# A change to a kernel

A Trainium2 kernel in raw Bass. Each change is traced through the code before it is run; then its result is given, and at the end why.

## The inputs

The reference program's inputs, by name, type and shape:

~~~text
x: float32 [16, 128, 128]
ctx_1024: float32 [16, 128, 128]
L0_xattn_igate_w: float32 [8, 384]
L0_xattn_igate_b: float32 [8]
L0_xattn_fgate_w: float32 [8, 384]
L0_xattn_fgate_b: float32 [8]
L0_xattn_ln_scale: float32 [128]
L0_ffn_k0: bool [256, 512]
L0_ffn_k1: bool [512, 512]
L0_ffn_k2: bool [512, 128]
L0_ffn_s0: float32 []
L0_ffn_s1: float32 []
L0_ffn_s2: float32 []
~~~

## The kernel

This version passes the check below. Parts that the changes do not touch are left out, as marked.

~~~python
from contextlib import ExitStack
import concourse.bass as bass
from concourse import mybir
F32 = mybir.dt.float32
F16 = mybir.dt.float16
BF16 = mybir.dt.bfloat16
U8 = mybir.dt.uint8
ALU = mybir.AluOpType
ACT = mybir.ActivationFunctionType
B, S, D = 16, 128, 128
NH = 8
DH = D // NH
GB = 4
# ... lines 14 to 25 stand in the diff
TOK = FG * S
XR = 3 * GB
# ... lines 28 to 34 stand in the diff
W0_SCALE = 2.0 ** -4
W1_SCALE = 2.0 ** -9
# ... lines 37 to 42 stand in the diff
    return tuple([(i, m) for i, m in part if 0 <= i < NF] for part in (early, late))
SUMS = [at for n in range(SLOTS) for part in ffn_of_slot(n) for at in part]
# ... lines 45 to 49 left out
def xattn_ffn(nc, x, ctx_in, igate_w, igate_b, fgate_w, fgate_b, ln_scale, k0, k1, k2, s0, s1, s2, running_max, out):
    with ExitStack() as stack:
        def sb(name, shape, dt=F32):
            return stack.enter_context(nc.sbuf_tensor(name, shape, dt))
        def ps(name, shape, dt=F32):
            return stack.enter_context(nc.psum_tensor(name, shape, dt))
        def sem(name):
            return stack.enter_context(nc.semaphore(name))
        ident = sb("ident", [128, 128])
        ident16 = sb("ident16", [128, 128], F16)
# ... lines 60 to 62 left out
        bias_in = sb("bias_in", [NH, 2])
# ... lines 64 to 71 stand in the diff
        k0_in = sb("k0_in", [128, 2, F], U8)
# ... lines 73 to 101 stand in the diff
        oT = sb("oT", [128, 2, 2, S])
# ... lines 103 to 114 left out
        x2T = sb("x2T", [128, 2, 2, TOK], F16)
# ... lines 116 to 125 stand in the diff
        x_loaded = [sem(f"x_loaded{g}") for g in range(NG)]
        gatew_loaded = sem("gatew_loaded")
        ffnw_loaded = sem("ffnw_loaded")
# ... lines 129 to 131 left out
        ident_ready = sem("ident_ready")
# ... lines 133 to 139 stand in the diff
        ffns_ready = sem("ffns_ready")
        w02_ready = sem("w02_ready")
        w1_ready = sem("w1_ready")
        q_stats = sem("q_stats")
        q_rstd = sem("q_rstd")
        xn_ready = sem("xn_ready")
        vals_ready = sem("vals_ready")
# ... lines 147 to 153 stand in the diff
        max_ready = sem("max_ready")
        m_ready = sem("m_ready")
        a_turned = sem("a_turned")
        a_ready = sem("a_ready")
# ... lines 158 to 169 stand in the diff
        oT_ready = sem("oT_ready")
        o_turned = sem("o_turned")
        o_read = sem("o_read")
# ... lines 173 to 191 left out
        def group_rows(dram, g):
# ... lines 193 to 206 stand in the diff
        def store(sp, f):
            sp.wait_ge(out_ready, f + 1)
# ... lines 209 to 212 left out
        def _(sp):
            def load_x(g):
                sp.dma_start(xs[:, GB * g:GB * (g + 1)], group_rows(x, g)).then_inc(x_loaded[g], 16)
            def load_ctx(g):
                sp.dma_start(cs_in[:, GB * g:GB * (g + 1)], group_rows(ctx_in, g)).then_inc(ctx_loaded[g], 16)
            for half in range(2):
                part = slice(2 * half, 2 * half + 2)
                sp.dma_start(xs[:, part], x[part].rearrange("b s d -> s b d")).then_inc(x0_loaded[half], 16)
            for n, bias in enumerate((igate_b, fgate_b)):
# ... lines 222 to 330 stand in the diff
                        h = 4 * half + i
                        last = pe.matmul(pO[32 * i:32 * i + VW, half], vals[:, n // GB % 2, n % GB, h],
                                         cmat[:, n % 2, h], start=True, stop=True)
                last.then_inc(pv_ready, 1)
            def turn_o(n):
                pe.wait_ge(oT_ready, n + 1)
                for half in range(2):
                    last = pe.transpose(pO[:, 2 + half], oT[:, n % 2, half], ident[:, :])
                last.then_inc(o_turned, 1)
# ... lines 340 to 346 stand in the diff
                pe.wait_ge(x2_low, n + 1)
                for part in range(2):
                    last = pe.transpose(x2_turns[:, f % 2, part, S * j:S * (j + 1)], x2p[:, n % 2, part], ident16[:, :])
# ... lines 350 to 355 stand in the diff
                        pe.wait_ge(out_ready, f_before + 1)
# ... lines 357 to 370 left out
                for u in range(FU):
# ... lines 372 to 380 left out
                    else:
                        pe.wait_ge(w1_ready, FT)
                        for k in range(FT):
                            if u == 0 and k % FU == 0:
                                pe.wait_ge(ffn_low, hidden_to(f, k // FU))
                            for part in range(2):
                                last = pe.matmul(bank[:, u], w1[:, k, columns], h1[:, k, part],
                                                 start=(k == 0 and part == 0), stop=(k == FT - 1 and part == 1))
# ... lines 389 to 395 stand in the diff
            for part in range(3):
                last = pe.transpose(pF[0][0:D, 0, 2 * NH * part:2 * NH * (part + 1)], gate_rows[:, D * part:D * (part + 1)],
                                    ident[0:2 * NH, 0:2 * NH])
# ... lines 399 to 459 stand in the diff
            def step(ins):
                own[0] += 1
                ins.then_inc(act_own, 1)
                act.wait_ge(act_own, own[0])
# ... lines 464 to 478 stand in the diff
                act.wait_ge(ffns_ready, 1)
                act.wait_ge(ffnw_loaded, 16 * 3)
# ... lines 481 to 515 stand in the diff
                               maxb[:, g % 2, j].rearrange("p h s -> p (h s)"), ACT.Exp, scale=-1.0).then_inc(exp_ready, 1)
            def take_o(n):
                act.wait_ge(pv_ready, n + 1)
                if n >= 2:
                    act.wait_ge(o_turned, n - 1)
                act.copy(oT[:, n % 2], pO[:, 0:2]).then_inc(oT_ready, 1)
# ... lines 522 to 533 left out
            def take_x2T(f):
                act.wait_ge(x2_turned, FG * (f + 1))
                if f >= 2:
                    act.wait_ge(ffn_sums, sums_to(f - 2, LAST // 2 - 1))
                act.copy(x2T[:, f % 2], x2_turns[:, f % 2]).then_inc(x2T_ready, 1)
            def high(f, m):
                if m == LAST:
                    return
                act.wait_ge(ffn_sums, sums_to(f, m))
                act.activation(hidden(f, m, 0), ffn_place(f, m), ACT.Relu).then_inc(ffn_high, 1)
            act.preload_act_table_set("natural_log_exp_and_others")
            act.dma_start(cs_in[:, 0:GB], group_rows(ctx_in, 0)).then_inc(ctx_loaded[0], 16)
            act.dma_start(gate_rows[0:NH, :], igate_w).then_inc(gatew_loaded, 16)
            act.dma_start(gate_rows[NH:2 * NH, :], fgate_w).then_inc(gatew_loaded, 16)
# ... lines 548 to 594 stand in the diff
            def mark(ins):
                own[0] += 1
                ins.then_inc(dve_own, 1)
                return own[0]
            def step(ins):
                dve.wait_ge(dve_own, mark(ins))
            def q_statistics(n):
                if n >= B:
                    return None
                if n < GB:
# ... lines 605 to 618 stand in the diff
                    after = q_statistics(n + 1) if n + 1 < first + count else None
                    q_moments(n, at)
                    at = after
            def norm_q(n):
                if n >= B:
# ... lines 624 to 633 stand in the diff
                    norm_q(n)
            def gate_scans(g):
                dve.wait_ge(f_ln_ready, g + 1)
                dve.wait_ge(f_neg_ready, g + 1)
                dve.wait_ge(gates_ready, 2 * g + 2)
                if g >= 1:
                    dve.wait_ge(m_ready, g)
                step(dve.tensor_tensor_scan(cumf[:, :], f_neg[:, :], f_ln[:, :], 0.0, ALU.add, ALU.add))
                if g >= 1:
                    dve.wait_ge(am_turned, g)
# ... lines 644 to 673 stand in the diff
            def normalizer_1(n):
# ... lines 675 to 681 stand in the diff
                return mark(dve.scalar_tensor_tensor(out=den[:, n % 2], in0=by_head(n)[:, :, ONE], scalar=EPS,
# ... lines 683 to 725 left out
            def low(f, m):
                if m == LAST:
# ... lines 728 to 730 left out
                    dve.scalar_tensor_tensor(out=outb[:, f % 2].rearrange("p j d -> p (j d)"), in0=ffn_place(f, m)[:, 0],
                                             scalar=s_work[:, 7:8],
                                             in1=x1[:, FG * f % XR:FG * f % XR + FG].rearrange("p j d -> p (j d)"),
                                             op0=ALU.mult, op1=ALU.add).then_inc(out_ready, 1)
                    return
# ... lines 736 to 744 stand in the diff
            q_span(0, 2)
# ... lines 746 to 753 left out
            norm_q(3)
# ... lines 755 to 773 stand in the diff
                behind_2 = 0 <= n - 2 < B
                for f, m in before:
                    low(f, m)
# ... lines 777 to 792 stand in the diff
                    at = normalizer_2(n - 1, at)
# ... lines 794 to 798 left out
                    x_moments(n - 2, x_at)
# ... lines 800 to 806 stand in the diff
                    low(f, m)
# ... lines 808 to 814 stand in the diff
            def step(ins):
                own[0] += 1
                ins.then_inc(pool_own, 1)
                pool.wait_ge(pool_own, own[0])
# ... lines 819 to 828 stand in the diff
            def take_values(n):
                if n >= B:
                    return
                g, j = divmod(n, GB)
                if j == 0:
                    pool.wait_ge(ctx_loaded[g], 16)
# ... lines 835 to 852 stand in the diff
                e = n % 2
# ... lines 854 to 875 left out
            def ffn_scalars():
# ... lines 877 to 882 left out
                step(pool.tensor_scalar(s_work[:, 6:7], s_work[:, 1:2], -W1_SCALE, None, ALU.mult))
# ... lines 884 to 908 stand in the diff
            pool.affine_select(out=never[:, :], in_=never[:, :], compare_op=ALU.is_ge, fill=NEVER, base=0,
                               pattern=[[1, S]], channel_multiplier=-1).then_inc(never_ready, 1)
# ... lines 911 to 932 stand in the diff
        'L0_xattn_ln_scale', 'L0_ffn_k0', 'L0_ffn_k1', 'L0_ffn_k2', 'L0_ffn_s0', 'L0_ffn_s1', 'L0_ffn_s2']
# ... lines 934 to 943 left out
    running_max = nc.dram_tensor("running_max", [NG, 128, S], F32, kind="Internal").ap()
# ... lines 945 to 948 left out
~~~

## The check

Each version is built for the chip and then run in the instruction-level simulator with its race detector on. The run must end, and the outputs must be finite and agree with the reference within bounds. A version can fail by a data race, a semaphore race, a deadlock, NaN or inf, wrong values, a read of memory that it has not written, or a refusal by the build. The simulator fills memory that was never written with NaN and refuses most reads of bytes that still belong to an earlier tile.

## Change 1, to the kernel above

~~~diff
--- before.py
+++ after.py
@@ -14,12 +14,12 @@
 NG = B // GB
 FG = 2
 NF = B // FG
-FFN_LAG = 5
+FFN_LAG = 4
 SLOTS = B + FFN_LAG + 2
 F = 512
 FT = F // 128
 FU = 2
-FB = 3
+FB = 2
 LAST = 2 * FT // FU
 VW = 32
 ONE = DH
@@ -28,7 +28,8 @@
 LN_EPS = 1e-5
 EPS = 1e-6
 LOWEST = -3.0e38
-DIRECT = GB
+DIRECT = 2
+LEAD = 3
 NEVER = 1e30
 QK_SCALE = 1.0 / DH ** 0.5
 X2_SCALE = 2.0 ** 12
@@ -37,6 +38,8 @@
 OUT_SCALE = 8.0 / (X2_SCALE * W0_SCALE * W1_SCALE)
 def spread_to(n):
     return sum(i >= DIRECT for i in range(n % (2 * GB), n + 1, 2 * GB))
+C_TURN, X_TURN = (2, 4, 6, 8), (3, 5, 7, 9)
+C_OUT, X_OUT = (2, 3, 5, 7), (2, 4, 6, 8)
 def ffn_of_slot(n):
     f, r = divmod(n - FFN_LAG, FG)
     early, late = (([(f - 1, 3)], [(f, 0), (f, 1)]), ([(f - 1, LAST)], [(f, 2)]))[r]
@@ -64,8 +67,8 @@
         gate_b = sb("gate_b", [128, 3])
         lns = sb("lns", [128, D])
         never = sb("never", [128, S], BF16)
-        head_parts = sb("head_parts", [128, 2, NH // 2])
-        head_rows = sb("head_rows", [128, NH // 2])
+        head_parts = sb("head_parts", [128, NH // 2])
+        head_rows = sb("head_rows", [128, 2])
         minus_half = sb("minus_half", [128, 2])
         s_in = sb("s_in", [128, 3])
         s_work = sb("s_work", [128, 8])
@@ -73,29 +76,29 @@
         k1_in = sb("k1_in", [128, FT, F], U8)
         k2_in = sb("k2_in", [128, FT, D], U8)
         w0 = sb("w0", [128, F], F16)
-        w0_less = sb("w0_less", [128, F], F16)
         w1 = sb("w1", [128, FT, F], F16)
         w2 = sb("w2", [128, FT, D], F16)
         xs = sb("xs", [128, B, D])
         cs_in = sb("cs_in", [128, B, D])
         vals = sb("vals", [128, 2, GB, NH, VW])
-        xn = sb("xn", [128, 2 * GB, D])
-        st_q = sb("st_q", [128, 2 * GB, 6])
-        mv_q = sb("mv_q", [128, 2 * GB, 2])
-        ve_q = sb("ve_q", [128, 2 * GB])
-        rs_q = sb("rs_q", [128, 2 * GB])
-        qcT = sb("qcT", [128, 2, GB, 2, S])
-        q_heads = sb("q_heads", [128, 2, GB, NH // 2, S])
+        xn = sb("xn", [128, B, D])
+        st_q = sb("st_q", [128, B, 6])
+        mv_q = sb("mv_q", [128, B, 2])
+        ve_q = sb("ve_q", [128, B])
+        rs_q = sb("rs_q", [128, B])
+        qcT = sb("qcT", [128, B, 2, S])
+        q_heads = sb("q_heads", [128, B, 2, S])
         f_neg = sb("f_neg", [128, S])
         f_abs = sb("f_abs", [128, S])
         f_exp = sb("f_exp", [128, S])
         f_ln = sb("f_ln", [128, S])
         cumf = sb("cumf", [128, S])
         a_row = sb("a_row", [128, S])
-        max_row = sb("max_row", [128, 2, S])
+        max_row = sb("max_row", [128, NG, S])
         m_row = sb("m_row", [128, S])
-        aT = sb("aT", [128, 2, GB, VW])
-        em = sb("em", [128, 2, GB, VW])
+        a_first = sb("a_first", [128, DIRECT, VW])
+        aT = sb("aT", [128, NG, GB, VW])
+        em = sb("em", [128, NG, GB, VW])
         maxb = sb("maxb", [128, 2, GB, NH, S])
         dmat = sb("dmat", [128, 2, NH, S])
         cmat = sb("cmat", [128, 2, NH, S])
@@ -116,10 +119,9 @@
         h1 = sb("h1", [128, FT, 2, TOK], F16)
         h2 = sb("h2", [128, FT, 2, TOK], F16)
         outb = sb("outb", [128, 2, FG, D])
-        pG = ps("pG", [128, 4, S])
-        pS = ps("pS", [128, NH, S])
+        pS = ps("pS", [128, NH // 2, 4 * S])
         pO = ps("pO", [128, 4, S])
-        pX = ps("pX", [128, NH // 2, S])
+        pX = ps("pX", [128, 4, S])
         pF = [ps(f"pF{i}", [128, 2, TOK], F32) for i in range(FB)]
         ctx_loaded = [sem(f"ctx_loaded{g}") for g in range(NG)]
         x0_loaded = [sem(f"x0_loaded{i}") for i in range(2)]
@@ -133,7 +135,6 @@
         never_ready = sem("never_ready")
         head_rows_ready = sem("head_rows_ready")
         consts_ready = sem("consts_ready")
-        q_heads_cleared = [sem(f"q_heads_cleared{p}") for p in range(2)]
         cleared = sem("cleared")
         gatew_turned = sem("gatew_turned")
         gatew_ready = sem("gatew_ready")
@@ -147,7 +148,7 @@
         turned = sem("turned")
         turned_out = sem("turned_out")
         q0_out = sem("q0_out")
-        q0_spread = sem("q0_spread")
+        heads_ready = sem("heads_ready")
         gates_ready = sem("gates_ready")
         f_neg_ready = sem("f_neg_ready")
         f_ln_ready = sem("f_ln_ready")
@@ -158,12 +159,12 @@
         a_taken = sem("a_taken")
         am_turned = sem("am_turned")
         am_ready = sem("am_ready")
-        max_stored = sem("max_stored")
+        max_stored = [sem(f"max_stored{g}") for g in range(NG)]
         max_spread = [[sem(f"max_spread{p}{j}") for j in range(GB)] for p in range(2)]
-        heads_spread = [sem(f"heads_spread{p}") for p in range(2)]
         scores_ready = sem("scores_ready")
         exp_ready = sem("exp_ready")
         direct_spread = sem("direct_spread")
+        direct_read = sem("direct_read")
         placed = sem("placed")
         c_ready = sem("c_ready")
         pv_ready = sem("pv_ready")
@@ -193,14 +194,19 @@
             return dram[GB * g:GB * (g + 1)].rearrange("b s d -> s b d")
         def ffn_place(f, m):
             return pF[SUMS.index((f, m)) % FB][:, :]
-        def direct_place(i, half):
-            if i % 2 == 1 and half == 1:
-                return pX[:, :]
-            bank = pF[2 if i % 2 else half]
-            return bank[:, :].rearrange("p a (h s) -> p (a h) s", s=S)
+        def pf_rows(bank):
+            return pF[bank][:, :].rearrange("p a (h s) -> p (a h) s", s=S)
+        def direct_place(half):
+            return pf_rows(half)
+        def scores_place(r):
+            return pS[:, r, 0:2 * S]
+        def ctx_place(g):
+            return pS[:, (0, 3)[g]].rearrange("p (j s) -> p j s", s=S) if g < 2 else pf_rows(0)
+        def gate_place(g, n):
+            return pS[:, 1 + n, 0:S] if g == 0 else pX[:, n] if g == 1 else pf_rows(1)[:, n]
+        def am_place(g, n):
+            return pX[:, n] if g == 0 else pX[:, 2 + n] if g == 1 else pf_rows(1)[:, 2 + n]
         x2_turns = pX[:, :].rearrange("p h s -> p (h s)").bitcast(F16).rearrange("p (f r t) -> p f r t", f=2, r=2)
-        def gate_place(g, n):
-            return pX[:, 0] if g == 0 and n == 0 else pG[:, n]
         def hidden(f, m, part):
             tile = FU * m % FT
             return (h1 if m < LAST // 2 else h2)[:, tile:tile + FU, part]
@@ -222,109 +228,94 @@
                 sp.dma_start(bias_in[:, n:n + 1], bias.rearrange("(h a) -> h a", a=1)).then_inc(gatew_loaded, 16)
             load_x(1)
             load_ctx(1)
+            load_x(2)
+            load_ctx(2)
+            load_x(3)
+            load_ctx(3)
             for k_dram, k_in in ((k0, k0_in), (k1, k1_in), (k2, k2_in)):
                 sp.dma_start(k_in[:, :, :], k_dram.rearrange("(c p) n -> p c n", p=128)).then_inc(ffnw_loaded, 16)
-            def spread_heads(g):
-                sp.wait_ge(q_heads_cleared[g % 2], 1)
-                if g == 0:
-                    sp.wait_ge(turned_out, 1)
-                    sp.wait_ge(q0_out, 1)
-                else:
-                    sp.wait_ge(turned_out, 2 * (g + 1))
-                if g >= 2:
-                    sp.wait_ge(scores_ready, GB * (g - 1))
-                first = 1 if g == 0 else 0
-                for h in range(NH):
-                    sp.dma_start(q_heads[DH * h:DH * (h + 1), g % 2, first:, h % 4],
-                                 qcT[DH * h:DH * (h + 1), g % 2, first:, 0]).then_inc(heads_spread[g % 2], 16)
-            def store_max(g):
+            for g in range(NG):
                 sp.wait_ge(max_ready, g + 1)
-                sp.dma_start(running_max[g], max_row[:, g % 2, :]).then_inc(max_stored, 16)
-            spread_heads(0)
-            load_x(2)
-            load_x(3)
-            load_ctx(2)
-            load_ctx(3)
-            for g in range(1, NG):
-                spread_heads(g)
-                store_max(g)
+                sp.dma_start(running_max[g], max_row[:, g]).then_inc(max_stored[g], 16)
             for f in range(NF):
                 store(sp, f)
             for p in range(2):
                 sp.wait_ge(out_stored[p], 16 * (NF // 2))
         @block.tensor
         def _(pe):
-            def turn_ctx(g, place):
+            def turn_ctx(g):
+                pe.wait_ge(ctx_loaded[g], 16)
+                if g == 2:
+                    pe.wait_ge(direct_read, 2 * DIRECT)
+                if g == 3:
+                    pe.wait_ge(turned_out, X_OUT[2])
                 for j in range(GB):
-                    last = pe.transpose(place[:, j], cs_in[:, GB * g + j], ident[:, :])
+                    last = pe.transpose(ctx_place(g)[:, j], cs_in[:, GB * g + j], ident[:, :])
                 last.then_inc(turned, 1)
             def turn_xn(first, count, place):
+                pe.wait_ge(xn_ready, first + count)
                 for j in range(count):
-                    last = pe.transpose(place[:, j], xn[:, (first + j) % (2 * GB)], ident[:, :])
+                    last = pe.transpose(place[:, j], xn[:, first + j], ident[:, :])
                 last.then_inc(turned, 1)
-            def turn_late_ctx(g):
-                pe.wait_ge(ctx_loaded[g], 16)
-                pe.wait_ge(am_ready, g)
-                turn_ctx(g, pG)
             def turn_late_xn(g):
-                pe.wait_ge(xn_ready, GB * (g + 1))
-                pe.wait_ge(turned_out, 2 * g + 1)
-                turn_xn(GB * g, GB, pG)
+                if g == 1:
+                    pe.wait_ge(am_ready, 1)
+                else:
+                    pe.wait_ge(turned_out, C_OUT[g])
+                turn_xn(GB * g, GB, pX if g == 1 else pf_rows(0))
             def gates(g):
                 if g == 0:
                     pe.wait_ge(gatew_ready, 1)
                     pe.wait_ge(q0_out, 1)
-                    pe.wait_ge(turned_out, 2)
-                else:
-                    pe.wait_ge(turned_out, 2 * (g + 1))
-                if g == 1:
-                    pe.wait_ge(am_ready, 1)
+                pe.wait_ge(turned_out, X_OUT[g])
+                if g == 2:
+                    pe.wait_ge(direct_read, 2 * DIRECT)
+                if g == 3:
+                    pe.wait_ge(am_ready, 3)
                 for n in (1, 0):
                     for part, w in ((1, wkv), (0, wq)):
                         for j in range(GB):
-                            last = pe.matmul(gate_place(g, n)[32 * j:32 * j + VW], w[:, n, :], qcT[:, g % 2, j, part],
+                            last = pe.matmul(gate_place(g, n)[32 * j:32 * j + VW], w[:, n, :], qcT[:, GB * g + j, part],
                                              start=(part == 1), stop=(part == 0))
                     last.then_inc(gates_ready, 1)
             def turn_am(g):
                 pe.wait_ge(m_ready, g + 1)
-                pe.transpose(pG[:, 2], a_row[:, :], ident[:, :])
-                pe.transpose(pG[:, 3], m_row[:, :], ident[:, :]).then_inc(am_turned, 1)
-            def spread_never(i):
-                if i >= 2:
-                    pe.wait_ge(exp_ready, i - 1)
+                pe.transpose(am_place(g, 0), a_row[:, :], ident[:, :])
+                pe.transpose(am_place(g, 1), m_row[:, :], ident[:, :]).then_inc(am_turned, 1)
+            def spread_max(i, half):
+                if i == 0:
+                    pe.wait_ge(never_ready, 1)
                 else:
-                    pe.wait_ge(never_ready, 1)
-                for half in range(2):
-                    pe.matmul(direct_place(i, half), ident16[:, :], never[:, :].unsqueeze(1).broadcast_to([128, 4, S]),
-                              start=True, stop=False)
-            def spread_max(i, half):
+                    pe.wait_ge(direct_read, 2 * (i - 1) + half + 1)
+                pe.matmul(direct_place(half), ident16[:, :], never[:, :].unsqueeze(1).broadcast_to([128, 4, S]),
+                          start=True, stop=False)
                 if i == 0:
                     pe.wait_ge(max_ready, 1)
                 for h in range(4 * half, 4 * half + 4):
                     row = 32 * i + h
-                    last = pe.matmul(direct_place(i, half)[:, h % 4], ident[:, row:row + 1].broadcast_to([128, 128]),
+                    last = pe.matmul(direct_place(half)[:, h % 4], ident[:, row:row + 1].broadcast_to([128, 128]),
                                      max_row[:, 0], start=False, stop=(h % 4 == 3))
                 last.then_inc(direct_spread, 1)
             def scores(n):
-                g, j = divmod(n, GB)
+                g = n // GB
                 if n == 0:
-                    pe.wait_ge(q0_spread, 1)
-                    pe.wait_ge(turned_out, 3)
-                elif n == 1 or j == 0:
-                    pe.wait_ge(heads_spread[g % 2], 16 * NH * (g // 2 + 1))
-                if n >= 1:
+                    pe.wait_ge(turned_out, C_OUT[1])
+                    pe.wait_ge(a_ready, 1)
+                else:
                     pe.wait_ge(c_ready, 2 * n)
-                for half in range(2):
-                    rows = slice(64 * half, 64 * (half + 1))
-                    last = pe.matmul(pS[:, 4 * half:4 * half + 4].rearrange("p h s -> p (h s)"), qcT[rows, g % 2, j, 1],
-                                     q_heads[rows, g % 2, j].rearrange("p h s -> p (h s)"), start=True, stop=True)
+                if n % GB == 0:
+                    pe.wait_ge(heads_ready, g + 1)
+                for r in range(NH // 2):
+                    rows = slice(32 * r, 32 * (r + 1))
+                    last = pe.matmul(scores_place(r), qcT[rows, n, 1], q_heads[rows, n].rearrange("p e s -> p (e s)"),
+                                     start=True, stop=True)
                 last.then_inc(scores_ready, 1)
             def weigh(n):
                 pe.wait_ge(vals_ready, n + 1)
                 if n >= 1:
                     pe.wait_ge(o_read, n)
                 else:
-                    pe.wait_ge(turned_out, 4)
+                    pe.wait_ge(turned_out, 1)
                 for half in range(2):
                     pe.wait_ge(c_ready, 2 * n + (half + 1 if n == 0 else 2))
                     for i in range(4):
@@ -340,7 +331,7 @@
             def turn_x2(n):
                 f, j = divmod(n, FG)
                 if n == 0:
-                    pe.wait_ge(exp_ready, DIRECT)
+                    pe.wait_ge(am_ready, 2)
                 if j == 0 and f >= 1:
                     pe.wait_ge(x2T_ready, f)
                 pe.wait_ge(x2_high, n + 1)
@@ -350,6 +341,10 @@
                 last.then_inc(x2_turned, 1)
             def ffn(f, m):
                 at = SUMS.index((f, m))
+                if at == 0:
+                    pe.wait_ge(turned_out, X_OUT[3])
+                if at == 1:
+                    pe.wait_ge(am_ready, 4)
                 if at >= FB:
                     f_before, m_before = SUMS[at - FB]
                     if m_before == LAST:
@@ -389,7 +384,7 @@
                 last.then_inc(ffn_sums, 1)
             def keep_busy(products):
                 for _ in range(products):
-                    pe.matmul(pF[FB - 1][:, 0, 0:128], ident[:, :], ident[:, :], start=True, stop=True)
+                    pe.matmul(pF[1][:, 0, 0:128], ident[:, :], ident[:, :], start=True, stop=True)
             pe.wait_ge(ident_ready, 1)
             keep_busy(8)
             pe.wait_ge(gatew_loaded, 16 * 4)
@@ -399,61 +394,53 @@
             for j in range(GB):
                 last = pe.matmul(pF[0][32 * j:32 * j + VW, 0, 6 * NH:6 * NH + 2], ident[0:NH, 0:VW], bias_in[:, :], start=True, stop=True)
             last.then_inc(gatew_turned, 1)
-            pe.wait_ge(xn_ready, 2)
             turn_xn(0, 2, pO)
-            pe.wait_ge(ctx_loaded[0], 16)
-            turn_ctx(0, pG)
-            pe.wait_ge(xn_ready, GB)
+            turn_ctx(0)
             turn_xn(2, 2, pX)
             keep_busy(2)
             gates(0)
-            spread_never(0)
-            pe.wait_ge(ctx_loaded[1], 16)
-            turn_ctx(1, pS)
+            turn_ctx(1)
             keep_busy(4)
             pe.wait_ge(a_ready, 1)
-            pe.transpose(pG[:, 2], a_row[:, :], ident[:, :]).then_inc(a_turned, 1)
+            pe.transpose(am_place(0, 0), a_row[:, :], ident[:, :]).then_inc(a_turned, 1)
             spread_max(0, 0)
             spread_max(0, 1)
             pe.wait_ge(m_ready, 1)
             pe.wait_ge(a_taken, 1)
-            pe.transpose(pG[:, 3], m_row[:, :], ident[:, :]).then_inc(am_turned, 1)
+            pe.transpose(am_place(0, 1), m_row[:, :], ident[:, :]).then_inc(am_turned, 1)
             scores(0)
-            spread_never(1)
             spread_max(1, 0)
             spread_max(1, 1)
-            pe.wait_ge(xn_ready, 2 * GB)
-            pe.wait_ge(turned_out, 1)
-            turn_xn(GB, GB, pO)
+            turn_late_xn(1)
             gates(1)
             for n in range(SLOTS):
-                g, k = divmod(n, GB)
-                prepare = n < B and g + 1 < NG
                 early, late = ffn_of_slot(n)
-                if prepare and k == 0 and n > 0:
-                    gates(g + 1)
                 if 0 < n < B:
                     scores(n)
-                if prepare and (k == 1 and g > 0 or n == 2):
-                    turn_am(g + 1)
-                if k == 3 and g + 2 < NG:
-                    turn_late_ctx(g + 2)
+                if n == 1:
+                    turn_ctx(2)
+                    turn_am(1)
+                if n == 2:
+                    gates(2)
+                if n == 3:
+                    turn_am(2)
+                    gates(3)
+                if n == 4:
+                    turn_am(3)
                 if 0 <= n - 1 < B:
                     weigh(n - 1)
-                if 0 <= n - 4 < B:
-                    turn_x2(n - 4)
-                if k == 3 and g + 2 < NG:
-                    turn_late_xn(g + 2)
+                if 0 <= n - 3 < B:
+                    turn_x2(n - 3)
+                if n == 2:
+                    turn_ctx(3)
                 for f, m in early:
                     ffn(f, m)
                 if 0 <= n - 1 < B:
                     turn_o(n - 1)
+                if n in (1, 2):
+                    turn_late_xn(n + 1)
                 for f, m in late:
                     ffn(f, m)
-                if n + 2 < DIRECT:
-                    spread_never(n + 2)
-                    spread_max(n + 2, 0)
-                    spread_max(n + 2, 1)
         @block.scalar
         def _(act):
             own = [0]
@@ -464,15 +451,16 @@
             def turn_out(at, out, place):
                 act.wait_ge(turned, at)
                 act.copy(out, place).then_inc(turned_out, 1)
-            def turn_out_late(g):
-                act.wait_ge(scores_ready, GB * (g - 1))
-                turn_out(2 * g + 2, qcT[:, g % 2, :, 1], pG[:, :])
+            def ctx_out(g):
+                turn_out(C_TURN[g], qcT[:, GB * g:GB * (g + 1), 1], ctx_place(g))
+            def xn_out(g):
+                turn_out(X_TURN[g], qcT[:, GB * g:GB * (g + 1), 0], pX[:, :] if g == 1 else pf_rows(0))
             def gate_logs(g):
                 act.wait_ge(gates_ready, 1 if g == 0 else 2 * (g + 1))
                 if g >= 1:
                     act.wait_ge(max_ready, g)
-                act.activation(f_neg[:, :], pG[:, 1], ACT.Relu, bias=gate_b[:, 2:3], scale=-1.0).then_inc(f_neg_ready, 1)
-                step(act.activation(f_abs[:, :], pG[:, 1], ACT.Abs, bias=gate_b[:, 1:2]))
+                act.activation(f_neg[:, :], gate_place(g, 1), ACT.Relu, bias=gate_b[:, 2:3], scale=-1.0).then_inc(f_neg_ready, 1)
+                step(act.activation(f_abs[:, :], gate_place(g, 1), ACT.Abs, bias=gate_b[:, 1:2]))
                 step(act.activation(f_exp[:, :], f_abs[:, :], ACT.Exp, scale=-1.0))
                 act.activation(f_ln[:, :], f_exp[:, :], ACT.Ln, bias=1.0).then_inc(f_ln_ready, 1)
             def ffn_weights_1(k):
@@ -481,35 +469,24 @@
                 act.activation(w1[:, k], k1_in[:, k], ACT.Identity, bias=s_work[:, 6:7],
                                scale=s_work[:, 5:6]).then_inc(w1_ready, 1)
             def take_m(g):
-                e = em[:, g % 2].rearrange("p j h -> p (j h)")
-                step(act.activation(e, pG[:, 3], ACT.Exp, scale=-1.0))
+                e = em[:, g].rearrange("p j h -> p (j h)")
+                step(act.activation(e, am_place(g, 1), ACT.Exp, scale=-1.0))
                 act.activation(e, e, ACT.Copy, bias=EPS).then_inc(am_ready, 1)
             def gate_out(g):
                 act.wait_ge(am_turned, g + 1)
-                if g >= 2:
-                    act.wait_ge(o_read, GB * (g - 1))
-                    act.wait_ge(placed, GB * (g - 2))
-                else:
-                    act.wait_ge(exp_ready, 2)
-                act.activation(aT[:, g % 2].rearrange("p j h -> p (j h)"), pG[:, 2], ACT.Copy, scale=-1.0)
+                act.activation(aT[:, g].rearrange("p j h -> p (j h)"), am_place(g, 0), ACT.Copy,
+                               scale=-1.0).then_inc(a_taken, 1)
                 take_m(g)
             def decay_direct(n, half):
-                if half == 0 and n >= 2:
-                    act.wait_ge(c_ready, 2 * (n - 1))
                 act.wait_ge(direct_spread, 2 * n + half + 1)
                 for h in range(4 * half, 4 * half + 4):
-                    last = act.activation(dmat[:, n % 2, h], direct_place(n, half)[:, h % 4], ACT.Exp,
-                                          bias=aT[:, 0, n, h:h + 1], scale=-1.0)
-                if half == 1:
-                    last.then_inc(exp_ready, 1)
+                    last = act.activation(dmat[:, n % 2, h], direct_place(half)[:, h % 4], ACT.Exp,
+                                          bias=a_first[:, n, h:h + 1], scale=-1.0)
+                last.then_inc(direct_read, 1)
             def decay(n):
-                if n >= B:
+                if not DIRECT <= n < B:
                     return
                 g, j = divmod(n, GB)
-                if n < DIRECT:
-                    decay_direct(n, 0)
-                    decay_direct(n, 1)
-                    return
                 act.wait_ge(max_spread[g % 2][j], 16 * spread_to(n))
                 act.wait_ge(c_ready, 2 * (n - 1))
                 act.activation(dmat[:, n % 2].rearrange("p h s -> p (h s)"),
@@ -548,47 +525,54 @@
             act.dma_start(lns[:, :], ln_scale.rearrange("(a d) -> a d", a=1).broadcast_to([128, D])).then_inc(lns_loaded, 16)
             for i, s in enumerate((s0, s1, s2)):
                 act.dma_start(s_in[:, i:i + 1], s.rearrange("(a d) -> a d", a=1).broadcast_to([128, 1])).then_inc(ffns_loaded, 16)
-            turn_out(1, qcT[:, 0, 0:2, 0], pO[:, 0:2])
-            turn_out(2, qcT[:, 0, :, 1], pG[:, :])
+            turn_out(1, qcT[:, 0:2, 0], pO[:, 0:2])
+            ctx_out(0)
             act.wait_ge(gatew_ready, 1)
             gate_logs(0)
-            turn_out(4, qcT[:, 1, :, 1], pS[:, 0:GB])
+            ctx_out(1)
             act.wait_ge(a_turned, 1)
-            act.copy(aT[:, 0].rearrange("p j h -> p (j h)"), pG[:, 2]).then_inc(a_taken, 1)
-            act.wait_ge(a_taken, 1)
-            decay(0)
+            step(act.copy(a_first[:, :].rearrange("p j h -> p (j h)"), am_place(0, 0)[:, 0:DIRECT * VW]))
+            act.activation(aT[:, 0].rearrange("p j h -> p (j h)"), am_place(0, 0), ACT.Copy, scale=-1.0).then_inc(a_taken, 1)
+            decay_direct(0, 0)
+            decay_direct(0, 1)
             act.wait_ge(am_turned, 1)
             take_m(0)
-            turn_out(5, qcT[:, 1, :, 0], pO[:, :])
             for n in range(SLOTS):
-                g, k = divmod(n, GB)
-                prepare = n < B and g + 1 < NG
                 early, late = ffn_of_slot(n)
                 for f, m in ffn_of_slot(n - 1)[1]:
-                    high(f, m)
-                if prepare and k == 0 and n > 0:
-                    gate_logs(g + 1)
-                if prepare and k == 1 and g > 0:
-                    gate_out(g + 1)
-                if 0 <= n - 1 < B:
-                    take_o(n - 1)
-                if k == 3 and g + 2 < NG:
-                    turn_out_late(g + 2)
-                    turn_out(2 * g + 7, qcT[:, g % 2, :, 0], pG[:, :])
-                if n == 2:
-                    gate_out(1)
-                if (n - FFN_LAG) % FG == 0 and 0 <= n - FFN_LAG < B:
-                    take_x2T((n - FFN_LAG) // FG)
-                decay(n + 1)
-                for f, m in early:
                     high(f, m)
                 if 0 <= n - 3 < B:
                     norm_x(n - 3)
                     x2_take_high(n - 3)
                 if n == 0:
+                    decay_direct(1, 0)
+                    xn_out(1)
+                    decay_direct(1, 1)
                     gate_logs(1)
-                if n < FT:
-                    ffn_weights_1(n)
+                if n == 1:
+                    ctx_out(2)
+                if n == 2:
+                    gate_logs(2)
+                if n == 3:
+                    gate_out(2)
+                    gate_logs(3)
+                if n == 4:
+                    gate_out(3)
+                if 0 <= n - 1 < B:
+                    take_o(n - 1)
+                if n == 1:
+                    gate_out(1)
+                if n == 2:
+                    ctx_out(3)
+                decay(n + 1)
+                if (n - FFN_LAG) % FG == 0 and 0 <= n - FFN_LAG < B:
+                    take_x2T((n - FFN_LAG) // FG)
+                if n in (1, 2):
+                    xn_out(n + 1)
+                for f, m in early:
+                    high(f, m)
+                if 1 <= n <= FT:
+                    ffn_weights_1(n - 1)
         @block.vector
         def _(dve):
             own = [0]
@@ -605,14 +589,12 @@
                     dve.wait_ge(x0_loaded[n // 2], 16)
                 elif n % GB == 0:
                     dve.wait_ge(x_loaded[n // GB], 16)
-                return mark(dve.bn_stats(st_q[:, n % (2 * GB)], xs[:, n]))
+                return mark(dve.bn_stats(st_q[:, n], xs[:, n]))
             def q_moments(n, stats):
                 if n >= B:
                     return
                 dve.wait_ge(dve_own, stats)
-                if n >= 2 * GB:
-                    dve.wait_ge(q_rstd, n - 2 * GB + 1)
-                dve.bn_aggr(mv_q[:, n % (2 * GB)], st_q[:, n % (2 * GB)]).then_inc(q_stats, 1)
+                dve.bn_aggr(mv_q[:, n], st_q[:, n]).then_inc(q_stats, 1)
             def q_span(first, count):
                 at = q_statistics(first)
                 for n in range(first, first + count):
@@ -624,10 +606,7 @@
                     return
                 dve.wait_ge(q_rstd, n + 1)
                 dve.wait_ge(q_stats, n + 1)
-                if n >= 2 * GB and n % GB == 0:
-                    dve.wait_ge(turned, 3 if n // GB == 2 else 5)
-                e = n % (2 * GB)
-                dve.tensor_scalar(xn[:, e], xs[:, n], mv_q[:, e, 0:1], rs_q[:, e:e + 1],
+                dve.tensor_scalar(xn[:, n], xs[:, n], mv_q[:, n, 0:1], rs_q[:, n:n + 1],
                                   ALU.subtract, ALU.mult).then_inc(xn_ready, 1)
             def norm_group(g):
                 for n in range(GB * g, GB * (g + 1)):
@@ -644,30 +623,21 @@
                 dve.scalar_tensor_tensor(out=a_row[:, :], in0=gate_place(g, 0), scalar=gate_b[:, 0:1], in1=cumf[:, :],
                                          op0=ALU.add, op1=ALU.add).then_inc(a_ready, 1)
                 dve.wait_ge(a_ready, g + 1)
-                if g == 2:
-                    dve.wait_ge(direct_spread, 2 * DIRECT)
-                if g == 3:
-                    dve.wait_ge(max_stored, 16)
-                dve.tensor_tensor_scan(max_row[:, g % 2], a_row[:, :], a_row[:, :], LOWEST,
+                dve.tensor_tensor_scan(max_row[:, g], a_row[:, :], a_row[:, :], LOWEST,
                                        ALU.max, ALU.max).then_inc(max_ready, 1)
                 dve.wait_ge(max_ready, g + 1)
-                dve.tensor_tensor(m_row[:, :], max_row[:, g % 2], cumf[:, :], ALU.subtract).then_inc(m_ready, 1)
+                dve.tensor_tensor(m_row[:, :], max_row[:, g], cumf[:, :], ALU.subtract).then_inc(m_ready, 1)
             def make_c(n):
-                dve.wait_ge(exp_ready, n + 1)
+                if n < DIRECT:
+                    dve.wait_ge(direct_read, 2 * (n + 1))
+                else:
+                    dve.wait_ge(exp_ready, n - DIRECT + 1)
                 if n >= 2:
                     dve.wait_ge(pv_ready, n - 1)
                 dve.wait_ge(scores_ready, n + 1)
-                if n == 0:
-                    for half in range(2):
-                        part = slice(4 * half, 4 * half + 4)
-                        dve.scalar_tensor_tensor(out=cmat[:, 0, part].rearrange("p h s -> p (h s)"),
-                                                 in0=pS[:, part].rearrange("p h s -> p (h s)"), scalar=QK_SCALE,
-                                                 in1=dmat[:, 0, part].rearrange("p h s -> p (h s)"),
-                                                 op0=ALU.mult, op1=ALU.mult).then_inc(c_ready, 1)
-                    return
-                dve.scalar_tensor_tensor(out=cmat[:, n % 2].rearrange("p h s -> p (h s)"),
-                                         in0=pS[:, :].rearrange("p h s -> p (h s)"), scalar=QK_SCALE,
-                                         in1=dmat[:, n % 2].rearrange("p h s -> p (h s)"),
+                dve.scalar_tensor_tensor(out=cmat[:, n % 2].rearrange("p (r e) s -> p r (e s)", e=2),
+                                         in0=pS[:, :, 0:2 * S], scalar=QK_SCALE,
+                                         in1=dmat[:, n % 2].rearrange("p (r e) s -> p r (e s)", e=2),
                                          op0=ALU.mult, op1=ALU.mult).then_inc(c_ready, 2)
             def by_head(n):
                 return pO[:, 2:4].rearrange("p a (i v) -> p (a i) v", v=VW)
@@ -675,7 +645,7 @@
                 dve.wait_ge(o_turned, n + 1)
                 dve.wait_ge(am_ready, n // GB + 1)
                 return mark(dve.scalar_tensor_tensor(out=den[:, n % 2], in0=by_head(n)[:, :, ONE], scalar=EPS,
-                                                     in1=em[:, n // GB % 2, n % GB, 0:NH],
+                                                     in1=em[:, n // GB, n % GB, 0:NH],
                                                      op0=ALU.subtract, op1=ALU.max, reverse0=True))
             def normalizer_2(n, before):
                 dve.wait_ge(dve_own, before)
@@ -736,9 +706,14 @@
                 dve.wait_ge(ffn_high, hidden_to(f, m))
                 dve.scalar_tensor_tensor(out=hidden(f, m, 1), in0=ffn_place(f, m), scalar=0.0, in1=hidden(f, m, 0),
                                          op0=ALU.max, op1=ALU.subtract).then_inc(ffn_low, 1)
+            def ffn_weights_0_2():
+                dve.wait_ge(ffns_ready, 1)
+                dve.wait_ge(ffnw_loaded, 16 * 3)
+                step(dve.tensor_tensor(w0[:, :], k0_in[:, 0], k0_in[:, 1], ALU.subtract))
+                dve.tensor_scalar(w0[:, :], w0[:, :], s_work[:, 4:5], None, ALU.mult)
+                dve.tensor_scalar(w2[:, :, :], k2_in[:, :, :], 2.0, 1.0, ALU.mult, ALU.subtract).then_inc(w02_ready, 1)
             def gate_cols(part):
                 return pF[0][0:D, 0, 2 * NH * part:2 * NH * (part + 1)].rearrange("p (n h) -> p n h", n=2)
-            dve.memset(q_heads[:, 0], 0.0).then_inc(q_heads_cleared[0], 1)
             step(dve.memset(wq[:, :, :], 0.0))
             dve.memset(wkv[:, :, :], 0.0).then_inc(cleared, 1)
             dve.wait_ge(cleared, 1)
@@ -755,19 +730,17 @@
             step(dve.tensor_scalar(gate_b[:, 2:3], gate_b[:, 1:2], -1.0, None, ALU.mult))
             dve.tensor_tensor(wkv[:, :, 0:NH], gate_cols(2), wkv[:, :, 0:NH], ALU.add).then_inc(gatew_ready, 1)
             dve.wait_ge(turned, 3)
-            dve.tensor_copy(qcT[:, 0, 2:4, 0], pX[:, 0:2]).then_inc(q0_out, 1)
+            dve.tensor_copy(qcT[:, 2:4, 0], pX[:, 0:2]).then_inc(q0_out, 1)
             dve.wait_ge(head_rows_ready, 1)
             dve.wait_ge(turned_out, 1)
-            dve.wait_ge(q_heads_cleared[0], 1)
-            dve.tensor_tensor(q_heads[:, 0, 0], qcT[:, 0, 0, 0].unsqueeze(1).broadcast_to([128, 4, S]),
-                              head_rows[:, :].unsqueeze(2).broadcast_to([128, 4, S]), ALU.mult).then_inc(q0_spread, 1)
-            q_span(GB, 2)
+            dve.wait_ge(q0_out, 1)
+            dve.tensor_scalar(q_heads[:, 0:GB, 0], qcT[:, 0:GB, 0], head_rows[:, 0:1], None, ALU.mult)
+            dve.tensor_scalar(q_heads[:, 0:GB, 1], qcT[:, 0:GB, 0], head_rows[:, 1:2], None, ALU.mult).then_inc(heads_ready, 1)
+            q_span(GB, GB)
             gate_scans(0)
-            q_span(GB + 2, 2)
             norm_group(1)
+            q_span(2 * GB, GB)
             for n in range(SLOTS):
-                g, k = divmod(n, GB)
-                prepare = n < B and g + 1 < NG
                 before = ffn_of_slot(n - 1)[1]
                 early, late = ffn_of_slot(n)
                 behind = 0 <= n - 1 < B
@@ -777,16 +750,12 @@
                 if n < B:
                     make_c(n)
                 if n == 0:
-                    q_span(2 * GB, GB)
-                if n == 1:
-                    gate_scans(1)
-                if prepare and k == 0 and n > 0:
-                    gate_scans(g + 1)
-                q_at = q_statistics(n + 3 * GB)
+                    q_span(3 * GB, GB)
+                    norm_group(2)
+                if 1 <= n < NG:
+                    gate_scans(n)
                 if behind:
                     at = normalizer_1(n - 1)
-                if n >= 2:
-                    norm_q(n + 3 * GB - 2)
                 if behind_2:
                     residual(n - 2)
                 if behind:
@@ -800,7 +769,6 @@
                 if behind:
                     head_out(n - 1, at)
                     at = h_statistics(n - 1)
-                q_moments(n + 3 * GB, q_at)
                 if behind:
                     h_moments(n - 1, at)
                 for f, m in early:
@@ -808,7 +776,9 @@
                 if behind:
                     h_centred(n - 1)
                 if n == 1:
-                    norm_group(2)
+                    norm_group(3)
+                if n == 2:
+                    ffn_weights_0_2()
         @block.gpsimd
         def _(pool):
             own = [0]
@@ -819,10 +789,8 @@
             def q_scale(n, count=1):
                 if n >= B:
                     return
-                e = n % (2 * GB)
+                e = n
                 pool.wait_ge(q_stats, n + count)
-                if n >= 2 * GB:
-                    pool.wait_ge(xn_ready, n + count - 2 * GB)
                 step(pool.tensor_scalar(ve_q[:, e:e + count], mv_q[:, e:e + count, 1], LN_EPS, None, ALU.add))
                 pool.tensor_tensor(rs_q[:, e:e + count], ve_q[:, e:e + count],
                                    minus_half[:, 0:1].broadcast_to([128, count]), ALU.pow).then_inc(q_rstd, count)
@@ -835,18 +803,24 @@
                 if n >= 2 * GB:
                     pool.wait_ge(pv_ready, n - 2 * GB + 1)
                 pool.tensor_copy(vals[:, g % 2, j, :, 0:DH], cs_in[:, n].rearrange("p (h d) -> p h d", d=DH)).then_inc(vals_ready, 1)
+            def heads(g):
+                part = slice(GB * g, GB * (g + 1))
+                pool.wait_ge(turned_out, X_OUT[g])
+                for e in range(2):
+                    last = pool.tensor_scalar(q_heads[:, part, e], qcT[:, part, 0], head_rows[:, e:e + 1], None, ALU.mult)
+                last.then_inc(heads_ready, 1)
             def place(n):
                 if not DIRECT <= n < B:
                     return
                 g, j = divmod(n, GB)
-                pool.wait_ge(am_ready, g + 1)
-                if n >= 3 * GB:
-                    pool.wait_ge(exp_ready, n - 2 * GB + 1)
-                pool.affine_select(out=maxb[:, g % 2, j], in_=aT[:, g % 2, j, 0:NH].unsqueeze(2).broadcast_to([128, NH, S]),
+                pool.wait_ge(a_taken, g + 1)
+                if n >= 2 * GB + DIRECT:
+                    pool.wait_ge(exp_ready, n - 2 * GB - DIRECT + 1)
+                pool.affine_select(out=maxb[:, g % 2, j], in_=aT[:, g, j, 0:NH].unsqueeze(2).broadcast_to([128, NH, S]),
                                    compare_op=ALU.is_ge, fill=NEVER, base=0, pattern=[[0, NH], [1, S]],
                                    channel_multiplier=-1).then_inc(placed, 1)
                 pool.wait_ge(placed, n - DIRECT + 1)
-                pool.wait_ge(max_stored, 16 * g)
+                pool.wait_ge(max_stored[g], 16)
                 pool.dma_start(maxb[:, g % 2, j], running_max[g:g + 1, 32 * j:32 * j + NH].broadcast_to([128, NH, S]),
                                accum_op=ALU.add).then_inc(max_spread[g % 2][j], 16)
             def hx_scale(n):
@@ -884,25 +858,20 @@
                 step(pool.tensor_tensor(s_work[:, 7:8], s_work[:, 2:3], s_work[:, 3:4], ALU.mult))
                 step(pool.tensor_tensor(s_work[:, 7:8], s_work[:, 7:8], s_in[:, 2:3], ALU.mult))
                 pool.tensor_scalar(s_work[:, 7:8], s_work[:, 7:8], OUT_SCALE, None, ALU.mult).then_inc(ffns_ready, 1)
-            def ffn_weights_0_2():
-                pool.wait_ge(ffns_ready, 1)
-                pool.wait_ge(ffnw_loaded, 16 * 3)
-                pool.tensor_scalar(w0[:, :], k0_in[:, 0], s_work[:, 4:5], None, ALU.mult)
-                step(pool.tensor_scalar(w0_less[:, :], k0_in[:, 1], s_work[:, 4:5], None, ALU.mult))
-                step(pool.tensor_tensor(w0[:, :], w0[:, :], w0_less[:, :], ALU.subtract))
-                pool.tensor_scalar(w2[:, :, :], k2_in[:, :, :], 2.0, 1.0, ALU.mult, ALU.subtract).then_inc(w02_ready, 1)
             step(pool.memset(minus_half[:, :], -0.5))
             step(pool.memset(ident[:, :], 0.0))
             pool.affine_select(out=ident[:, :], in_=ident[:, :], compare_op=ALU.not_equal, fill=1.0, base=0,
                                pattern=[[-1, 128]], channel_multiplier=1).then_inc(ident_ready, 1)
             pool.wait_ge(ident_ready, 1)
             step(pool.tensor_copy(ident16[:, :], ident[:, :]))
-            step(pool.memset(head_parts[:, :, :], 1.0))
-            step(pool.affine_select(out=head_parts[:, :, :], in_=head_parts[:, :, :], compare_op=ALU.is_ge, fill=0.0,
-                                    base=0, pattern=[[-64, 2], [-DH, 4]], channel_multiplier=1))
-            step(pool.affine_select(out=head_parts[:, :, :], in_=head_parts[:, :, :], compare_op=ALU.is_ge, fill=0.0,
-                                    base=DH - 1, pattern=[[64, 2], [DH, 4]], channel_multiplier=-1))
-            pool.tensor_tensor(head_rows[:, :], head_parts[:, 0], head_parts[:, 1], ALU.add).then_inc(head_rows_ready, 1)
+            step(pool.memset(head_parts[:, :], 1.0))
+            step(pool.affine_select(out=head_parts[:, :], in_=head_parts[:, :], compare_op=ALU.is_ge, fill=0.0,
+                                    base=0, pattern=[[-2 * DH, 4]], channel_multiplier=1))
+            step(pool.affine_select(out=head_parts[:, :], in_=head_parts[:, :], compare_op=ALU.is_ge, fill=0.0,
+                                    base=DH - 1, pattern=[[2 * DH, 4]], channel_multiplier=-1))
+            step(pool.tensor_tensor(head_parts[:, 0:2], head_parts[:, 0:2], head_parts[:, 2:4], ALU.add))
+            step(pool.tensor_tensor(head_rows[:, 0:1], head_parts[:, 0:1], head_parts[:, 1:2], ALU.add))
+            pool.tensor_scalar(head_rows[:, 1:2], head_rows[:, 0:1], -1.0, 1.0, ALU.mult, ALU.add).then_inc(head_rows_ready, 1)
             q_scale(0, 2)
             q_scale(2, 2)
             step(pool.memset(never[:, :], 0.0))
@@ -911,22 +880,27 @@
             step(pool.memset(vals[:, :, :, :, DH:VW], 0.0))
             pool.memset(vals[:, :, :, :, ONE:ONE + 1], 1.0).then_inc(consts_ready, 1)
             pool.wait_ge(consts_ready, 1)
-            pool.memset(q_heads[:, 1], 0.0).then_inc(q_heads_cleared[1], 1)
             take_values(0)
             pool.wait_ge(lns_loaded, 16)
             pool.tensor_scalar(lns[:, :], lns[:, :], 1.0 / X2_SCALE, None, ALU.mult).then_inc(lns_ready, 1)
             q_scale(GB, GB)
+            take_values(1)
+            take_values(2)
+            for n in range(DIRECT, LEAD):
+                place(n)
+            q_scale(2 * GB, GB)
+            place(LEAD)
+            take_values(3)
+            q_scale(3 * GB, GB)
             ffn_scalars()
-            for n in range(1, GB):
-                take_values(n)
-            q_scale(2 * GB, GB)
-            ffn_weights_0_2()
             for n in range(SLOTS):
-                place(n + 2)
-                take_values(n + GB)
                 if 0 <= n - 3 < B:
                     x2_take_low(n - 3)
-                q_scale(n + 3 * GB)
+                if n > 0:
+                    place(n + LEAD)
+                take_values(n + GB)
+                if 1 <= n < NG:
+                    heads(n)
                 if 0 <= n - 1 < B + 1:
                     hx_scale(n)
 _INS = ['x', 'ctx_1024', 'L0_xattn_igate_w', 'L0_xattn_igate_b', 'L0_xattn_fgate_w', 'L0_xattn_fgate_b',
~~~

### Trace

1. The diff, hunk by hunk.
- Constants: `FFN_LAG` 5→4, `FB` 3→2, `DIRECT` 4→2, `LEAD`, and the turn tables `C_TURN/X_TURN/C_OUT/X_OUT`.
- SBUF: `xn`, `st_q` and their kin grow to 16 slots. `qcT`, `q_heads`, `max_row`, `aT` and `em` lose their rings. `a_first` is new, `w0_less` goes, `head_parts/head_rows` are reshaped.
- PSUM: `pG` goes; `pS` becomes four full banks; two `pF` remain.
- Semaphores: `heads_ready`, `direct_read` and per-group `max_stored` arrive; `q_heads_cleared`, `heads_spread` and `q0_spread` go.
- Place functions: new bank choices for ctx, gate, am and direct.
- SP: head-spreading DMAs removed, loads all issued early.
- PE: new turn, gate, spread and scores order; `turn_x2(n - 3)`.
- ACT: new outs, `decay_direct` only for n = 0, 1, `gate_out` increments `a_taken`.
- DVE: no ring waits, new `make_c`, `ffn_weights_0_2` moved here.
- Pool: `heads`, a new `place` order, new head masks.

2. Space. `pS` [128,4,512] fp32 is 4 banks; `pO`, `pX`, two `pF` make 8. That fits exactly. SBUF grows mainly by `xn` 4 KiB, `qcT` 8 KiB, and 1 KiB each in `max_row`, `aT`, `em`; `q_heads` stays 16 KiB and `w0_less` gives back 1 KiB. The largest printed tiles (`maxb` 32, `qcT` 16, `q_heads` 16, six of 8 KiB) stay far under 208 KiB.

3. Do the turn numbers match? PE increments `turned`: xn 0-1 =1, ctx0 =2, xn 2-3 =3, ctx1 =4, xn1 =5, then slot 1 ctx2 =6, xn2 =7, slot 2 ctx3 =8, xn3 =9. This is `C_TURN, X_TURN`. ACT increments `turned_out`: 1, ctx0 2, ctx1 3, xn1 4, ctx2 5, xn2 6, ctx3 7, xn3 8. This is `C_OUT, X_OUT`, with q 2-3 covered by `q0_out`.

4. Banks of `pS` at the start. ctx0 uses bank 0, `gate_place(0, n)` banks 2 (n=1) and 1 (n=0), ctx1 bank 3. ACT may read bank 2 after `gates_ready` 1 while PE writes bank 1: different banks. `scores(0)` overwrites all four after `turned_out` 3 (banks 0, 3) and `a_ready` 1 (bank 1 read by DVE, which itself waited `f_ln_ready`, so bank 2 was read). Closed.

5. Scores use four 32-row tiles. The Trainium skill's tensor page on row tiling allows start partitions 0/32/64/96, and its PSUM page forbids different row tiles in one bank at once. `scores_place(r)` is `pS[:, r, 0:2 * S]`, one bank each. The increment is on the last matmul, and the tensor page states that matmuls complete in program order. `scores(n)` waits `c_ready` 2n, so `make_c(n-1)` has read the banks. Head order: bank r, half e is head 2r+e. The masks keep p in [32k, 32k+16) for e=0 and the complement for e=1; `make_c` views `cmat` as `(r e)`. The values agree.

6. `pX` over time: xn 2-3 is read by DVE (`q0_out` 1, waited in `gates(0)`). `a_row` goes to `pX[:, 0]`; ACT reads it twice, the second read incrementing `a_taken`; only then is `m_row` turned. `turn_late_xn(1)` waits `am_ready` 1; `gates(1)` waits `turned_out` 4. `turn_am(1)` waits `m_ready` 2, which follows DVE's and ACT's gate reads. `turn_x2(0)` waits `am_ready` 2; the first turn of each later pair waits `x2T_ready`. No reader overlaps a writer.

7. `pF[0]`: gate weights read by DVE (`gatew_ready`, waited in `gates(0)`), then direct halves. `spread_max(1, 0)` waits `direct_read` 1, `spread_max(1, 1)` waits 2. ctx2 waits 4, xn2 waits `turned_out` 5, ctx3 waits 6, xn3 waits 7, first ffn sum waits 8. `pF[1]`: `keep_busy`, direct half 1, `gates(2)` after `direct_read` 4, `turn_am(2)` after `m_ready` 3, `gates(3)` after `am_ready` 3, `turn_am(3)` after `m_ready` 4, second ffn sum after `am_ready` 4. Every reuse is guarded.

8. Can `heads_ready` be met by the wrong engine? DVE increments for group 0, Pool for 1 to 3. Pool `heads(1)` waits `turned_out` 4, which ACT gives after `turned` 5, issued by PE after `scores(0)`, whose wait was `heads_ready` 1. Pool's increment cannot come before that wait. Group 0 also waits `turned_out` 1 and `q0_out` 1 for its four rows.
Both mask products are on one in-order queue; on Pool each core finishes its share of the first before the second, so the last completion covers both.

9. Decay. `direct_spread` reaches 4 and `decay_direct` waits 1, 2, 3, 4. `a_first` holds 2*32 = 64 columns and is followed by `step`. `exp_ready` now counts from n=2: `make_c(2)` waits 1, `make_c(15)` waits 14 = 16 − 2. Maxb reuse: `place(10)` waits `exp_ready` 1, which is `decay(2)`; `place(8)` takes slot 0, never used by a direct token. `spread_to(8)` = 1, `spread_to(10)` = 2: right. `placed` is 1 for n=2, then in order 3, 4, and so on.

10. Deadlock in slots 0 to 4? Before the loop PE needs `direct_read` 2 and `xn_ready` 8; ACT's direct group 0 and DVE's `norm_group(1)` (Pool `q_scale(GB, GB)`) supply them.
Slot 1: `turn_am(1)` needs DVE `gate_scans(1)`, which follows `make_c(1)`; that needs `scores(1)`, issued earlier by PE, and `direct_read` 4. ACT's `take_o(0)` then precedes `gate_out(1)`; PE issues `weigh(0)` with no need of `gate_out(1)`. Pool's `place(4)` waits only for that.
Slot 2: `gates(2)` needs `turned_out` 6; ACT passes `decay(2)` first, supplied by the pre-loop `place(2)`. `xn_ready` 16 comes from DVE slot 1 and the pre-loop `q_scale(3 * GB, GB)`, whose statistics come from DVE slot 0.
Slot 3: `gates(3)` needs `am_ready` 3, from ACT after `norm_x(0)`, a product of slot 2; the `hx_scale` internals are left out. `heads(3)` needs `turned_out` 8 from slot 2.
Slot 4: `turn_am(3)`, `gate_out(3)`, then `turn_x2(1)`, `take_x2T(0)`, first sums. No cycle appears.

11. FFN with two banks. `SUMS` runs (0,0),(0,1),(0,2),(0,3),(1,0),(1,1),(0,4),(1,2),(1,3). (1,1) in slot 6 reuses the bank of (0,3); its `low` runs in DVE slot 6 after `turn_o(5)`, which PE issues before its late sums. (1,3) in slot 8 waits `out_ready` 1, from slot 7. Last: f=7 ends with (7,4) in slot 21, and `SLOTS` = 22. Closed.

12. DVE `ffn_weights_0_2`: the difference of two byte weights is exact in fp16, stepped, then scaled in place; `w02_ready` is on the last instruction of an in-order queue. `ffns_ready` comes from Pool before its loop. `w1_ready` 4 comes in ACT slot 4, before (0,2) in slot 5.

13. Removed ring waits: `xn`, statistics, `qcT`, `q_heads`, `max_row`, `aT` and `em` each now have one slot per token or group, so no overwrite remains. `f_neg`, `cumf`, `a_row`, `m_row` keep their `max_ready`, `m_ready` and `am_turned` waits.

14. Weighing. No fault was found. The riskiest new access is PE's reuse of `pF[1]` for gates, turned maxima and ffn sums; `pe.wait_ge(am_ready, 3)` and `pe.wait_ge(am_ready, 4)` close it. What remains uncertain is the left-out moment and x2 code under the shorter lag. The forecast is that the version passes.

Verdict before the run: it passes the check (chance of passing: 84 in 100).

### Result

The version passed the check.

## Why change 1 passed

A near version failed with a semaphore race:

~~~text
SemaphoreRace: SP (I-70) increments semaphore 143:max_stored from 32 to 48 and is not ordered after Pool (I-2462)'s wait for it >= 32, which can be met by SP (I-68) (incremented it to 32) and also by this update: on hardware the wait may pass after either.
~~~

From that version to this one:

~~~diff
--- before.py
+++ after.py
@@ -160,5 +160,5 @@
         am_turned = sem("am_turned")
         am_ready = sem("am_ready")
-        max_stored = sem("max_stored")
+        max_stored = [sem(f"max_stored{g}") for g in range(NG)]
         max_spread = [[sem(f"max_spread{p}{j}") for j in range(GB)] for p in range(2)]
         scores_ready = sem("scores_ready")
@@ -237,5 +237,5 @@
             for g in range(NG):
                 sp.wait_ge(max_ready, g + 1)
-                sp.dma_start(running_max[g], max_row[:, g]).then_inc(max_stored, 16)
+                sp.dma_start(running_max[g], max_row[:, g]).then_inc(max_stored[g], 16)
             for f in range(NF):
                 store(sp, f)
@@ -821,5 +821,5 @@
                                    channel_multiplier=-1).then_inc(placed, 1)
                 pool.wait_ge(placed, n - DIRECT + 1)
-                pool.wait_ge(max_stored, 16 * (g + 1))
+                pool.wait_ge(max_stored[g], 16)
                 pool.dma_start(maxb[:, g % 2, j], running_max[g:g + 1, 32 * j:32 * j + NH].broadcast_to([128, NH, S]),
                                accum_op=ALU.add).then_inc(max_spread[g % 2][j], 16)
~~~

The place where it could most easily have broken is the store of the running maximum. SP now issues `sp.dma_start(running_max[g], max_row[:, g])` for the groups back to back, each gated only by `sp.wait_ge(max_ready, g + 1)`, and nothing on SP waits for an earlier store or for Pool's use of it.

In the near version all four stores raise one `max_stored`, and Pool waits `16 * (g + 1)`. For group 1 that is 32. The message names SP's increment from 32 to 48 as not ordered after that wait; as neither SP nor anything that its `max_ready` wait follows has waited for group 1's store, it is not ordered after all the increments that the wait counts either, so the wait can be met by either store.

The rule comes from the message and from the Trainium skill's DMA page: with two DMAs in flight on one semaphore, a later DMA's early engine completions can fill the count before the earlier data has landed. Pool could then add `running_max[1]` before it was all written.

In this version `max_stored[g]` has exactly one increment of 16, and `pool.wait_ge(max_stored[g], 16)` can be met only by group g's store. The old kernel could share one semaphore because, for g of 1 and 2, `gate_scans(g + 1)` ran in slot `GB * g` after `make_c(GB * g)`, whose decay waited for Pool's spread of group g; the store of group g + 1 therefore followed Pool's wait for group g. This change runs `gate_scans(n)` in slots 1 to 3, which removes that order.

On a chip. No chip run of this version is shown, and a pass in the simulator leaves that open.

The trace in hindsight. The forecast was right. No step decided the point the near version broke on: step 1 only lists "per-group `max_stored`", and step 13 treats the removed ring waits only as overwrites, and no step asks what used to order the stores on a shared count. Step 8 asked the right kind of question, but of `heads_ready` only.

Step 10 has an unproved detail: "`gates(3)` needs `am_ready` 3, from ACT after `norm_x(0)`, a product of slot 2". The wait and the order on ACT stand, and `norm_x(n - 3)` at slot 3 is token 0, whose `residual(n - 2)` runs in slot 2; the rest lies in left-out lines, so the phrase is unproved rather than wrong. Step 10's "Pool's `place(4)` waits only for that" is false: `place(4)` also waits at `pool.wait_ge(max_stored[g], 16)`, the very wait on which the near version failed.

Steps 10 and 11 lean on left-out moment and x2 lines; the pass settles that doubt for the simulator.

To carry over. When a change lets several DMAs run ahead on one queue, or removes what ordered them, check that each increment a wait does not count is ordered after that wait or after the increments it counts, or split the semaphore, for example one semaphore per group.
